# A change to a kernel

A Trainium2 kernel in raw Bass. Each change is traced through the code before it is run; then its result is given, and at the end why.

## The inputs

The reference program's inputs, by name, type and shape:

~~~text
L0_attn_x: float32 [2, 1024, 128]
L0_attn_W_kv_down: float32 [128, 128]
L0_attn_W_k_up: float32 [128, 128]
L0_attn_W_v_up: float32 [128, 128]
L0_attn_W_q: float32 [128, 128]
L0_attn_W_q_rope: float32 [128, 32]
L0_attn_W_k_rope: float32 [128, 32]
L0_attn_W_o: float32 [128, 128]
L0_ffn_gate_W: float32 [8, 128]
L0_ffn_w1_e: float32 [8, 128, 512]
L0_ffn_w3_e: float32 [8, 128, 512]
L0_ffn_w2_e: float32 [8, 512, 128]
L0_ffn_w1_s: float32 [8, 128, 64]
L0_ffn_w3_s: float32 [8, 128, 64]
L0_ffn_w2_s: float32 [8, 64, 128]
L1_attn_in_w: float32 [128, 512]
L1_attn_conv_w: float32 [256, 1, 4]
L1_attn_conv_b: float32 [256]
L1_attn_x_proj_w: float32 [256, 96]
L1_attn_dt_w: float32 [64, 256]
L1_attn_dt_b: float32 [256]
L1_attn_A_log: float32 [256, 16]
L1_attn_D: float32 [256]
L1_attn_out_w: float32 [256, 128]
L1_attn_norm_w: float32 [128]
L1_ffn_k0: bool [256, 512]
L1_ffn_k1: bool [512, 512]
L1_ffn_k2: bool [512, 128]
L1_ffn_s0: float32 []
L1_ffn_s1: float32 []
L1_ffn_s2: float32 []
~~~

## The kernel

This version passes the check below. Parts that the changes do not touch are left out, as marked.

~~~python
from contextlib import ExitStack, contextmanager
import concourse.bass as bass
from concourse import mybir
F32 = mybir.dt.float32
F32R = mybir.dt.float32r
BF16 = mybir.dt.bfloat16
U8 = mybir.dt.uint8
ALU = mybir.AluOpType
ACT = mybir.ActivationFunctionType
AX = mybir.AxisListType
P = 128
B, T, D = 2, 1024, 128
NT = T // P
NC = T // 512
NH, HD, DR = 16, 8, 32
GH = 4
NG = NH // GH
SCORE_SCALE = float(HD + DR) ** -0.5
E, F, NS = 8, 512, 8
NF = F // P
DI, DS, DTR = 256, 16, 64
NHALF = DI // P
EPS = 1e-5
ROPE_ROWS = 3 * DR
NOPE_ROW = ROPE_ROWS
MAX_ROW = NOPE_ROW + 3 * HD
UNITS = [(c, kt) for c in range(NC) for kt in range(4 * (c + 1))]
# ... lines 28 to 33 stand in the diff
def bits(ap):
    return ap.bitcast(F32)
@contextmanager
def stage(nc, of, *names):
    if of not in SEMAPHORES:
        SEMAPHORES[of] = {n: nc.alloc_semaphore(f"{of}_{n}") for n in names}
    sems = SEMAPHORES[of]
    with nc.Block() as block:
# ... lines 42 to 47 stand in the diff
def allocate(nc, ctx):
    def sb(name, shape, dt=F32):
        return ctx.enter_context(nc.sbuf_tensor(name, shape, dt))
    s = Tensors()
    s.sb = sb
    s.ps = ctx.enter_context(nc.psum_tensor("banks", [P, 8, 512], F32))
    s.ident = sb("ident", [P, P])
    s.ident_b = sb("ident_b", [P, P], BF16)
    s.mask = sb("mask", [P, P])
    s.mask_b = sb("mask_b", [P, P], BF16)
    s.head_rows = sb("head_rows", [NH, P])
    s.x = sb("x", [P, NT, D])
# ... lines 60 to 65 left out
    s.attn_dram = nc.dram_tensor("attn_scratch", [NH, HD + 1, T], F32, kind="Internal").ap()
    s.qk_dram = nc.dram_tensor("qk_scratch", [2, 2, P, T], F32, kind="Internal").ap()
    return s
def setup_attention(nc, s, i):
    sb = s.sb
    s.cos = sb("cos", [ROPE_ROWS, T])
    s.sin = sb("sin", [ROPE_ROWS, T])
# ... lines 73 to 83 left out
    with stage(nc, "setup_attention", "loaded", "ready") as (block, q):
        @block.sync
        def _(sp):
            for dst, src in loads:
                sp.dma_start(dst[:, :], src).then_inc(q["loaded"], 16)
            sp.dma_start(s.w_rope[:, 0, :], i["L0_attn_W_q_rope"]).then_inc(q["loaded"], 16)
            sp.dma_start(s.w_rope[:, 1, :], i["L0_attn_W_k_rope"]).then_inc(q["loaded"], 16)
        @block.vector
        def _(dve):
            nc.vector.memset(s.neghalf[:, :], -0.5)
            dve.wait_ge(q["loaded"], 16 * (len(loads) + 2))
# ... lines 95 to 102 left out
def layer_norm(nc, s, terms, out=None):
    with stage(nc, "layer_norm", "summed", "stats", "aggregated", "with_eps", "rstd_ready", "normed", "turned",
# ... lines 105 to 122 left out
        def _(pool):
            pool.wait_ge(q["with_eps"], 1)
            nc.gpsimd.tensor_tensor(s.rstd[:, :], s.veps[:, :], s.neghalf[:, :], ALU.pow).then_inc(q["rstd_ready"], 1)
        if out is not None:
            @block.sync
            def _(sp):
                for i in range(NT):
                    sp.wait_ge(q["normed"], i + 1)
                    sp.dma_start(out(i), s.x[:, i, :]).then_inc(q["stored"], 16)
                sp.wait_ge(q["stored"], 16 * NT)
            return
        @block.tensor
        def _(pe):
            for i in range(NT):
                pe.wait_ge(q["normed"], i + 1)
                mm = nc.tensor.transpose(s.ps[:, 2 + i // 4, P * (i % 4):P * (i % 4 + 1)], s.x[:, i, :], s.ident[:, :])
                if i % 4 == 3:
                    mm.then_inc(q["turned"], 1)
        @block.scalar
        def _(act):
            for c in range(NC):
                act.wait_ge(q["turned"], c + 1)
# ... lines 145 to 151 stand in the diff
        def _(sp):
            sp.dma_start(s.x[:, :, :], x_row.rearrange("(i p) d -> p i d", p=P)).then_inc(q["x_loaded"], 16)
            for w in range(2):
                sp.wait_ge(q["hi_ready"], w + 1)
                sp.dma_start(s.qk_dram[w, 0], bits(t.nope[w][0][:, :])).then_inc(q["stored"], 16)
                sp.wait_ge(q["lo_ready"], w + 1)
                sp.dma_start(s.qk_dram[w, 1], bits(t.nope[w][1][:, :])).then_inc(q["stored"], 16)
            sp.wait_ge(q["stored"], 64)
        @block.tensor
        def _(pe):
            pe.wait_ge(q["x_loaded"], 16)
            for i in range(NT):
                mm = nc.tensor.transpose(ps[:, i // 4, P * (i % 4):P * (i % 4 + 1)], s.x[:, i, :], s.ident[:, :])
            mm.then_inc(q["turned"], 1)
            def project(bank, rows, lhsT, rhs):
                for c in range(NC):
                    mm = nc.tensor.matmul(ps[0:rows, bank + c, :], lhsT, rhs[:, 512 * c:512 * (c + 1)],
                                          start=True, stop=True)
                return mm
# ... lines 171 to 175 left out
            project(6, ROPE_ROWS, rot(0, 0), s.xT)
            project(0, ROPE_ROWS, rot(0, 1), s.xT).then_inc(q["rot_done"], 1)
            pe.wait_ge(q["ckv_ready"], 1)
            project(2, P, s.w["W_k_up"][:, :], t.ckvT).then_inc(q["k_done"], 1)
            pe.wait_ge(q["products"], 2)
            project(6, ROPE_ROWS, rot(1, 0), t.ckvT)
            project(0, ROPE_ROWS, rot(1, 1), t.ckvT).then_inc(q["rot_done"], 1)
            pe.wait_ge(q["lo_ready"], 1)
            for i in range(NT):
                mm = nc.tensor.matmul(ps[:, 4 + i // 4, P * (i % 4):P * (i % 4 + 1)], t.ckvT[:, P * i:P * (i + 1)],
                                      s.w["W_v_up"][:, :], start=True, stop=True)
            mm.then_inc(q["v_done"], 1)
        @block.scalar
        def _(act):
            act.wait_ge(q["turned"], 1)
            nc.scalar.copy(s.xT[:, :], ps[:, 0:2, :]).then_inc(q["xT_ready"], 1)
            act.wait_ge(q["ckv_done"], 1)
            nc.scalar.copy(t.ckvT[:, :], ps[:, 2:4, :]).then_inc(q["ckv_ready"], 1)
            act.wait_ge(q["q_done"], 1)
            nc.scalar.copy(t.nope[0][0][:, :], ps[:, 4:6, :]).then_inc(q["hi_ready"], 1)
            act.wait_ge(q["k_done"], 1)
            nc.scalar.copy(t.nope[1][0][:, :], ps[:, 2:4, :]).then_inc(q["hi_ready"], 1)
            for w in range(2):
                act.wait_ge(q["rotated"], w + 1)
                nc.scalar.copy(t.rot_st[w][:, :], t.rot[w][:, :]).then_inc(q["rot_hi"], 1)
                if w == 0:
                    act.wait_ge(q["v_done"], 1)
                    nc.scalar.copy(t.v16[:, :, :, 0:HD],
                                   ps[:, 4:6, :].rearrange("p c (i h d) -> p (c i) h d", i=4, d=HD))
# ... lines 205 to 213 stand in the diff
            nc.vector.tensor_tensor(t.nope[0][1][:, :], ps[:, 4:6, :].rearrange("p c t -> p (c t)"),
                                    bits(t.nope[0][0][:, :]), ALU.subtract).then_inc(q["lo_ready"], 1)
            for w in range(2):
                dve.wait_ge(q["rot_done"], w + 1)
                if w == 1:
                    dve.wait_ge(q["rotated"], 1)
                a, b = t.rot[w], t.rot_lo
                nc.vector.tensor_tensor(a[:, :], ps[0:ROPE_ROWS, 6:8, :].rearrange("p c t -> p (c t)"), s.cos[:, :],
                                        ALU.mult).then_inc(q["products"], 1)
                if w == 1:
                    dve.wait_ge(q["stacked"], 1)
                nc.vector.tensor_tensor(t.part[:, :], ps[0:ROPE_ROWS, 0:2, :].rearrange("p c t -> p (c t)"), s.sin[:, :],
                                        ALU.mult).then_inc(q["products"], 1)
                dve.wait_ge(q["products"], 2 * (w + 1))
                nc.vector.tensor_tensor(a[:, :], a[:, :], t.part[:, :], ALU.add).then_inc(q["rotated"], 1)
                if w == 0:
                    dve.wait_ge(q["hi_ready"], 2)
                    nc.vector.tensor_tensor(t.nope[1][1][:, :], ps[:, 2:4, :].rearrange("p c t -> p (c t)"),
# ... lines 232 to 271 stand in the diff
                sp.wait_ge(q["evacuated"], NC * g + c + 1)
# ... lines 273 to 303 stand in the diff
                    mm = nc.tensor.matmul(ps[:, bank, w - P:w], s.ident_b[:, :], s.mask_b[:, :], start=False, stop=True)
                mm.then_inc(q["max_ready"], 1)
            def max_turn(g):
# ... lines 307 to 327 stand in the diff
                    pe.wait_ge(q["v_copied"], g + 1)
                    if g:
# ... lines 330 to 358 stand in the diff
                act.wait_ge(q["pv_done"], NU * g + (4 if c == 0 else NU))
# ... lines 360 to 378 stand in the diff
                if g >= 2:
# ... lines 380 to 395 stand in the diff
            for g in range(NG):
                for m, (j, i, h) in enumerate(PIECES):
                    n = NPC * g + m
                    k0 = 512 * h
                    w = min(P * (i + 1), 512 * (h + 1)) - k0
# ... lines 401 to 407 stand in the diff
                    .then_inc(q["combined"], 1)
                dve.wait_ge(q["max_turned"], g + 1)
                if g:
                    dve.wait_ge(q["rows_loaded"], 32 * g)
                nc.vector.tensor_copy(t.nmT[0][:, :], ps[0:GH * NT, MAX_BANK, 0:P]).then_inc(q["hi_copied"], 1)
                dve.wait_ge(q["hi_copied"], g + 1)
                nc.vector.tensor_tensor(t.nmT[1][:, :], ps[0:GH * NT, MAX_BANK, 0:P], bits(t.nmT[0][:, :]), ALU.subtract)\
                    .then_inc(q["lo_copied"], 1)
def attention_output(nc, s, t):
    ps = s.ps
    with stage(nc, "attention_output", "loaded", "inverted", "spread", "divided", "projected") as (block, q):
        @block.sync
        def _(sp):
            sp.dma_start(t.den[:, :], s.attn_dram[:, HD, :]).then_inc(q["loaded"], 16)
            sp.dma_start(t.uT[:, :], s.attn_dram[:, 0:HD, :]).then_inc(q["loaded"], 16)
        @block.vector
        def _(dve):
            dve.wait_ge(q["loaded"], 32)
            nc.vector.reciprocal(t.rden[:, :], t.den[:, :]).then_inc(q["inverted"], 1)
            dve.wait_ge(q["spread"], 1)
            nc.vector.tensor_tensor(t.oT[:, :], t.uT[:, :], ps[:, 2:4, :].rearrange("p c t -> p (c t)"), ALU.mult)\
                .then_inc(q["divided"], 1)
        @block.tensor
        def _(pe):
            pe.wait_ge(q["inverted"], 1)
            for c in range(NC):
                mm = nc.tensor.matmul(ps[:, 2 + c, :], s.head_rows[:, :], t.rden[:, 512 * c:512 * (c + 1)],
                                      start=True, stop=True)
            mm.then_inc(q["spread"], 1)
            pe.wait_ge(q["divided"], 1)
            for i in range(NT):
                nc.tensor.matmul(ps[:, i // 4, P * (i % 4):P * (i % 4 + 1)], t.oT[:, P * i:P * (i + 1)], s.w["W_o"][:, :],
                                 start=True, stop=True)
def first_layer_attention(nc, s, x_row):
    with ExitStack() as ctx:
# ... lines 443 to 451 stand in the diff
            t.ckvT = sbe("ckvT", [P, T])
            t.nope = [[sbe(f"{w}_{h}", [P, T], F32R) for h in ("hi", "lo")] for w in "qk"]
# ... lines 454 to 478 stand in the diff
        t.oT = sb("oT", [P, T])
        attention_output(nc, s, t)
    layer_norm(nc, s, lambda i: nc.vector.tensor_tensor(s.x[:, i, :], s.x[:, i, :],
# ... lines 482 to 490 stand in the diff
    s.gate_wT = s.sb("gate_wT", [P, E])
    s.rank = s.sb("rank", [P, NT, E])
    gate_w = s.sb("gate_w", [E, D])
    with stage(nc, "setup_experts", "stored", "loaded", "turned") as (block, q):
        @block.tensor
        def _(pe):
            pe.wait_ge(q["loaded"], 32)
            nc.tensor.transpose(s.ps[:, 0, 0:E], gate_w[:, :], s.ident[0:E, 0:E]).then_inc(q["turned"], 1)
        @block.vector
        def _(dve):
            dve.wait_ge(q["turned"], 1)
            nc.vector.tensor_copy(s.gate_wT[:, :], s.ps[:, 0, 0:E])
        @block.sync
        def _(sp):
            for m, w in enumerate((i["L0_ffn_w1_e"], i["L0_ffn_w3_e"])):
# ... lines 506 to 509 left out
            for m, w in enumerate((i["L0_ffn_w1_s"], i["L0_ffn_w3_s"])):
# ... lines 511 to 514 left out
            sp.dma_start(gate_w[:, :], i["L0_ffn_gate_W"]).then_inc(q["loaded"], 16)
            sp.dma_start(s.rank[:, :, :], i["rank"]).then_inc(q["loaded"], 16)
            sp.wait_ge(q["loaded"], 32)
            sp.wait_ge(q["stored"], 16 * (5 + NF))
def gating(nc, s, t):
    ps = s.ps
    def over_experts(ap):
        return ap.rearrange("p (i o) -> p i o", o=1).broadcast_to([P, NT, E])
    with stage(nc, "gating", "logits", "step", "turned", "rows", "exped", "stored") as (block, q):
        @block.tensor
        def _(pe):
            for i in range(NT):
                mm = nc.tensor.matmul(ps[:, 0, E * i:E * (i + 1)], s.xT[:, P * i:P * (i + 1)], s.gate_wT[:, :],
                                      start=True, stop=True)
            mm.then_inc(q["logits"], 1)
            pe.wait_ge(q["step"], 19)
            for i in range(NT):
                mm = nc.tensor.transpose(ps[0:NE, 1 + i // 4, P * (i % 4):P * (i % 4 + 1)], t.gates[:, i, :], s.ident[:, :])
            mm.then_inc(q["turned"], 1)
        @block.scalar
        def _(act):
            act.wait_ge(q["step"], 2)
            nc.scalar.activation(t.prob[:, :, :], t.prob[:, :, :], ACT.Exp).then_inc(q["exped"], 1)
            act.wait_ge(q["turned"], 1)
            nc.scalar.copy(t.gateT[:, :], ps[0:NE, 1:3, :]).then_inc(q["rows"], 1)
        @block.vector
        def _(dve):
# ... lines 542 to 551 left out
            then(red(t.m[:, :], logits, AX.X, ALU.max))
            then(tt(prob, logits, over_experts(t.m[:, :]), ALU.subtract))
            dve.wait_ge(q["exped"], 1)
            then(red(t.m[:, :], prob, AX.X, ALU.add))
# ... lines 556 to 558 left out
            for k in range(2):
                then(red(t.m[:, :], left, AX.X, ALU.max))
                then(tt(pick, left, over_experts(t.m[:, :]), ALU.is_equal))
                then(tt(pick, pick, s.rank[:, :, :], ALU.mult))
                then(red(t.m[:, :], pick, AX.X, ALU.max))
# ... lines 564 to 568 left out
            assert count[0] + 1 == 19
        @block.sync
        def _(sp):
            sp.wait_ge(q["rows"], 1)
            sp.dma_start(s.gate_dram[:, :], t.gateT[:, :]).then_inc(q["stored"], 16)
            sp.wait_ge(q["stored"], 16)
def experts(nc, s, t):
    ps = s.ps
    A, U, ACC = 0, 2, 4
    NUNIT = UNITS_OF_STEP
    LAG = 3
    with stage(nc, "experts", "weights_loaded0", "weights_loaded1", "gate_loaded0", "gate_loaded1", "whi_done",
# ... lines 581 to 586 left out
        def schedule(eng, prepare, units):
# ... lines 588 to 594 left out
            units(8, 0, iter(()))
        def nothing(k, p, before):
            return iter(())
        @block.sync
        def _(sp):
            for k in range(NE):
                p = k % 2
                if k >= 2:
                    sp.wait_ge(q["wlo_done"], 3 * (k - 1))
                    sp.wait_ge(q["gated"], NC * (k - 1))
                sp.dma_start(t.raw[p][:, :, :], s.w_dram[k].rearrange("m p f -> p m f")).then_inc(weights_loaded[p], 16)
                sp.dma_start(t.gate[p][:, :], s.gate_dram[k].partition_broadcast(P)).then_inc(gate_loaded[p], 16)
        @block.tensor
        def _(pe):
            def hidden(k, p, u):
                n = k * NUNIT + u
                c, f = u // NF, u % NF
                if f == 0:
                    pe.wait_ge(q["xglo_done"], k * NC + c + 1)
                passed(pe, q["silu_done"], n - 1)
                passed(pe, q["h_done"], n - 1)
                for bank, m, x in ((A, 0, (t.xhi, t.xlo)), (U, 1, (t.xghi[p], t.xglo[p]))):
# ... lines 617 to 619 left out
                    for g, (wp, xp) in enumerate(((0, 0), (0, 1), (1, 0))):
                        mm = nc.tensor.matmul(ps[:, bank + u % 2, :], w[wp], x[xp][:, chunk(c)],
                                              start=g == 0, stop=g == 2)
                mm.then_inc(q["hidden_ready"], 1)
            def out(k, p, u, first, last):
# ... lines 625 to 630 left out
                for g, (wp, hp) in enumerate(((0, 0), (0, 1), (1, 0))):
                    mm = nc.tensor.matmul(ps[:, ACC + c, :], w[wp], t.h[hp][u % 4][:, :],
                                          start=first and f == 0 and g == 0, stop=last and f == NF - 1 and g == 2)
                mm.then_inc(q["acc_done"], 1)
            def units(k, p, pieces):
                start = isinstance(k, int) and k == 0
                for u in range(NUNIT):
                    hidden(k, p, u)
                    if u >= LAG:
                        out(k, p, u - LAG, start, isinstance(k, int) and k == NE - 1)
                    elif not start:
                        out(k - 1, 1 - p, u + NUNIT - LAG, False, False)
            schedule(pe, nothing, units)
            for u in range(NUNIT - LAG, NUNIT):
                out(NE - 1, 0, u, False, True)
        @block.scalar
        def _(act):
            def prepare(k, p, before):
                for m in range(3):
                    if m == 0:
                        act.wait_ge(weights_loaded[p], before * 16 + 16)
                        passed(act, q["hidden_ready"], NUNIT * (k - 1) if not isinstance(k, int) or k >= 2 else 0)
                    if m == 2:
                        passed(act, q["acc_done"], NUNIT * (k - 1) if not isinstance(k, int) or k >= 2 else 0)
                    nc.scalar.copy(t.w[p][0][:, m, :], t.raw[p][:, m, :]).then_inc(q["whi_done"], 1)
                    yield
                for c in range(NC):
                    act.wait_ge(q["gated"], k * NC + c + 1)
                    nc.scalar.copy(t.xghi[p][:, chunk(c)], t.xg[:, chunk(c)]).then_inc(q["xghi_done"], 1)
                    yield
            def silu(k, u):
                n = k * NUNIT + u
                act.wait_ge(q["hidden_ready"], n + 1)
                passed(act, q["h_done"], n - 1)
                nc.scalar.activation(t.g[u % 2][:, :], ps[:, A + u % 2, :], ACT.Silu).then_inc(q["silu_done"], 1)
            def high(k, u):
                n = k * NUNIT + u
                act.wait_ge(q["h_done"], n + 1)
                passed(act, q["acc_done"], n - 3)
                nc.scalar.copy(t.h[0][u % 4][:, :], t.hf[u % 2][:, :]).then_inc(q["hhi_done"], 1)
            def units(k, p, pieces):
                for u in range(NUNIT):
# ... lines 673 to 675 left out
                    if u >= 3:
                        next(pieces, None)
                high(k, NUNIT - 1)
                for _ in pieces:
# ... lines 680 to 682 left out
        def _(pool):
            def units(k, p, pieces):
                for u in range(NUNIT):
                    n = k * NUNIT + u
                    pool.wait_ge(q["hhi_done"], n + 1)
                    nc.gpsimd.tensor_tensor(t.h[1][u % 4][:, :], t.hf[u % 2][:, :], bits(t.h[0][u % 4][:, :]), ALU.subtract)\
                        .then_inc(q["hlo_done"], 1)
            schedule(pool, nothing, units)
        @block.vector
        def _(dve):
            def prepare(k, p, before):
                for c in range(NC):
                    if c == 0:
                        dve.wait_ge(gate_loaded[p], before * 16 + 16)
                    passed(dve, q["xglo_done"], k * NC + c - 1)
# ... lines 698 to 706 left out
                for c in range(NC):
                    dve.wait_ge(q["xghi_done"], k * NC + c + 1)
# ... lines 709 to 723 left out
def expert_output(nc, s, t):
    with stage(nc, "expert_output", "copied", "turned") as (block, q):
        @block.scalar
        def _(act):
            nc.scalar.copy(t.accT[:, :], s.ps[:, 4:6, :]).then_inc(q["copied"], 1)
        @block.tensor
        def _(pe):
            pe.wait_ge(q["copied"], 1)
            for i in range(NT):
                nc.tensor.transpose(s.ps[:, i // 4, P * (i % 4):P * (i % 4 + 1)], t.accT[:, P * i:P * (i + 1)], s.ident[:, :])
def first_layer_experts(nc, s):
    with ExitStack() as ctx:
        def sb(name, shape, dt=F32):
            return ctx.enter_context(nc.sbuf_tensor(name, shape, dt))
# ... lines 738 to 757 left out
            def _(dve):
                nc.vector.tensor_copy(t.xhi[:, :], s.xT[:, :]).then_inc(q["hi"], 1)
                dve.wait_ge(q["hi"], 1)
                nc.vector.tensor_tensor(t.xlo[:, :], s.xT[:, :], bits(t.xhi[:, :]), ALU.subtract)
# ... lines 762 to 765 left out
def setup_state_space(nc, s, i):
    sb = s.sb
# ... lines 768 to 776 left out
    with stage(nc, "setup_state_space", "loaded", "exped") as (block, q):
        @block.sync
        def _(sp):
# ... lines 780 to 795 left out
            with nc.allow_non_contiguous_dma(reason="single columns"):
                for dst, src in loads:
                    sp.dma_start(dst, src).then_inc(q["loaded"], 16)
        @block.scalar
        def _(act):
            act.wait_ge(q["loaded"], 16 * s.n_loads)
            nc.scalar.activation(s.a_neg[:, :, :], s.a_neg[:, :, :], ACT.Exp).then_inc(q["exped"], 1)
        @block.vector
        def _(dve):
            dve.wait_ge(q["exped"], 1)
            nc.vector.tensor_scalar(s.a_neg[:, :, :], s.a_neg[:, :, :], -1.0, None, ALU.mult)
            nc.vector.tensor_copy(s.bc_rows[:, :], bc_rows[:, :])
def mixer_inputs(nc, s, t):
    ps = s.ps
    def flat(bank, rows=slice(0, P)):
# ... lines 811 to 813 left out
    with stage(nc, "mixer_inputs", "step", "rms", "turned", "hT_ready", "u_done", "conv_start", "conv", "u_ready",
# ... lines 815 to 845 left out
        def _(pool):
            for h in range(NHALF):
                nc.gpsimd.memset(t.upad[h][:, 0:3], 0.0)
            pool.wait_ge(q["step"], 3)
            nc.gpsimd.tensor_tensor(t.ss[:, :], t.ss[:, :], s.neghalf[:, :], ALU.pow).then_inc(q["rms"], 1)
        @block.tensor
        def _(pe):
            def project(bank, lhsT, rhs, start=True, stop=True):
                for c in range(NC):
                    mm = nc.tensor.matmul(ps[:, bank + c, :], lhsT, rhs[:, 512 * c:512 * (c + 1)], start=start, stop=stop)
                return mm
            pe.wait_ge(q["step"], 4)
            for i in range(NT):
                mm = nc.tensor.transpose(ps[:, i // 4, P * (i % 4):P * (i % 4 + 1)], t.h[:, i, :], s.ident[:, :])
# ... lines 860 to 867 left out
            for h in range(NHALF):
                mm = project(0, s.x_proj[:, h, :], t.u[h], h == 0, h == NHALF - 1)
# ... lines 870 to 900 left out
def scan(nc, s, t):
    ps = s.ps
    Y, BB, CC = 0, 4, 6
    def flat(bank):
        return ps[:, bank:bank + 2, :].rearrange("p c t -> p (c t)")
    with stage(nc, "scan", "b_ready", "c_ready", "c_copied", "decay", "input", "state", "weighted",
               "summed") as (block, q):
        @block.tensor
        def _(pe):
            def spread(bank, n):
                for c in range(NC):
                    mm = nc.tensor.matmul(ps[:, bank + c, :], s.bc_rows[:, n:n + 1].broadcast_to([P, P]),
                                          t.bc[:, 512 * c:512 * (c + 1)], start=True, stop=True)
                return mm
            def gather(n):
                for h in range(NHALF):
                    pe.wait_ge(q["weighted"], NHALF * n + h + 1)
                    for c in range(NC):
                        mm = nc.tensor.matmul(ps[:, Y + 2 * h + c, :], s.ident[:, :], t.w[h][n % 2][:, 512 * c:512 * (c + 1)],
# ... lines 920 to 971 left out
    ps = s.ps
    with stage(nc, "mixer_output", "summed", "gated") as (block, q):
        @block.vector
        def _(dve):
            for h in range(NHALF):
                nc.vector.scalar_tensor_tensor(t.du[h][:, :], t.u[h][:, :], s.cols[:, 2, h:h + 1],
                                               ps[:, 2 * h:2 * h + 2, :].rearrange("p c t -> p (c t)"),
                                               ALU.mult, ALU.add).then_inc(q["summed"], 1)
                dve.wait_ge(q["summed"], h + 1)
                nc.vector.tensor_tensor(t.delta[h][:, :], t.du[h][:, :], t.sres[h][:, :], ALU.mult).then_inc(q["gated"], 1)
        @block.tensor
        def _(pe):
            pe.wait_ge(q["gated"], 2)
            for i in range(NT):
                for h in range(NHALF):
                    nc.tensor.matmul(ps[:, 4 + i // 4, P * (i % 4):P * (i % 4 + 1)], t.delta[h][:, P * i:P * (i + 1)],
                                     s.out_w[:, h, :], start=h == 0, stop=h == NHALF - 1)
def second_layer_mixer(nc, s):
    with ExitStack() as ctx:
        def sb(name, shape, dt=F32):
            return ctx.enter_context(nc.sbuf_tensor(name, shape, dt))
# ... lines 993 to 1011 left out
    sb = s.sb
# ... lines 1013 to 1023 left out
            def _(sp):
                for dst, src in ((k0, i["L1_ffn_k0"]), (k1, i["L1_ffn_k1"]), (k2, i["L1_ffn_k2"])):
                    sp.dma_start(dst[:, :, :], src.rearrange("(c p) f -> p c f", p=P)).then_inc(q["loaded"], 16)
                for n, a in enumerate((i["L1_ffn_s0"], i["L1_ffn_s1"], i["L1_ffn_s2"])):
                    sp.dma_start(s.scales[:, n:n + 1], a.partition_broadcast(P)).then_inc(q["loaded"], 16)
            @block.vector
            def _(dve):
                dve.wait_ge(q["loaded"], 96)
                nc.vector.tensor_tensor(diff[:, :], k0[:, 0, :], k0[:, 1, :], ALU.subtract).then_inc(q["diffed"], 1)
                nc.vector.tensor_scalar(s.d1[:, :, :], k1[:, :, :], 2.0, -1.0, ALU.mult, ALU.add)
                nc.vector.tensor_scalar(s.d2[:, :, :], k2[:, :, :], 2.0, -1.0, ALU.mult, ALU.add)
                nc.vector.tensor_scalar(s.scales[:, 0:2], s.scales[:, 0:2], 2.0, None, ALU.mult)
                dve.wait_ge(q["diffed"], 1)
                nc.vector.tensor_scalar(s.d0[:, :], diff[:, :], 2.0, None, ALU.mult)
def second_layer_dense(nc, s, out_rows):
    ps = s.ps
    with ExitStack() as ctx:
        def sb(name, shape, dt=F32):
            return ctx.enter_context(nc.sbuf_tensor(name, shape, dt))
# ... lines 1043 to 1045 left out
        with stage(nc, "second_layer_dense", "x_hi", "x_lo", "product", "relu_done", "hi_done", "lo_done",
                   "out") as (block, q):
            @block.tensor
            def _(pe):
                for n in range(2 * NF):
                    layer, f = n // NF, n % NF
                    bank = 2 * (n % 4)
# ... lines 1053 to 1058 left out
                    for c in range(NC):
                        for kc in range(1 if layer == 0 else NF):
                            w = (s.d0[:, P * f:P * (f + 1)] if layer == 0 else s.d1[:, kc, P * f:P * (f + 1)])
                            for part in range(2):
                                x = xp[part][:, 512 * c:512 * (c + 1)] if layer == 0 else hp[0][part][:, kc, 512 * c:512 * (c + 1)]
                                mm = nc.tensor.matmul(ps[:, bank + c, :], w, x, start=kc == 0 and part == 0,
# ... lines 1065 to 1073 left out
            def _(act):
                for n in range(2 * NF):
                    act.wait_ge(q["product"], n + 1)
                    if n >= 2:
                        act.wait_ge(q["lo_done"], n - 1)
                    nc.scalar.activation(hf[n % 2][:, :], ps[:, 2 * (n % 4):2 * (n % 4) + 2, :].rearrange("p c t -> p (c t)"),
                                         ACT.Relu, scale=s.scales[:, n // NF:n // NF + 1]).then_inc(q["relu_done"], 1)
# ... lines 1081 to 1116 left out
        def _(sp):
            sp.dma_start(o.rearrange("(i p) d -> p i d", p=P), s.x[:, :, :]).then_inc(q["d"], 16)
            sp.wait_ge(q["d"], 16)
# ... lines 1120 to 1153 left out
~~~

## The check

Each version is built for the chip and then run in the instruction-level simulator with its race detector on. The run must end, and the outputs must be finite and agree with the reference within bounds. A version can fail by a data race, a semaphore race, a deadlock, NaN or inf, wrong values, a read of memory that it has not written, or a refusal by the build. The simulator fills memory that was never written with NaN and refuses most reads of bytes that still belong to an earlier tile. The race detector takes semaphore waits and drains, with what follows from them, as order. Queue order serves between TensorE's matmuls and transposes, except in the row-tile case below; on another engine it does not order a compute instruction's write after an earlier compute instruction's read, whatever the distance. It also counts as data races, when nothing orders them, two engines on one PSUM bank and 32-partition quadrant, reads included; two matmuls from different row tiles of one tiling mode into one bank and quadrant; and two Pool instructions in which different Q7 cores both read or both write the same 16 partitions, the cores being counted from each operand's start partition. A wait on an engine's compute instruction covers its earlier compute instructions. Most reads of SBUF or PSUM bytes last written under another tensor's name are refused, padding included.

## Change 1, to the kernel above

~~~diff
--- before.py
+++ after.py
@@ -28,6 +28,7 @@
 NU = len(UNITS)
 PIECES = [(j, i, h) for j in range(GH) for i in range(NT) for h in range(1 + i // 4)]
 NPC = len(PIECES)
+NST = 3
 SEMAPHORES = {}
 class Tensors:
     pass
@@ -42,6 +43,11 @@
         yield block, sems
     for q in sems.values():
         nc.sync.sem_clear(q)
+def passed(e, sem, value):
+    if not isinstance(value, int) or value > 0:
+        e.wait_ge(sem, value)
+def over_heads(rows):
+    return rows[:, :].rearrange("p (o t) -> p o t", o=1).broadcast_to([ROPE_ROWS, GH, T])
 def unit_width(c, kt):
     q0 = max(512 * c, P * kt)
     return q0, 512 * (c + 1) - q0
@@ -145,7 +151,7 @@
                 nc.scalar.copy(s.xT[:, 512 * c:512 * (c + 1)], s.ps[:, 2 + c, :])
 def projections(nc, s, t, x_row):
     with stage(nc, "projections", "x_loaded", "turned", "xT_ready", "ckv_done", "q_done", "rot_done", "ckv_ready",
-               "hi_ready", "lo_ready", "banks67_free", "banks01_free", "k_done", "v_done", "v_ready", "products",
+               "hi_ready", "lo_ready", "k_done", "v_done", "v_ready", "products",
                "rotated", "rot_hi", "rot_lo", "stacked", "filled", "stored") as (block, q):
         ps = s.ps
         @block.sync
@@ -205,9 +211,8 @@
                 act.wait_ge(q["rot_lo"], w + 1)
                 lo = slice(2 * DR, 3 * DR) if w == 0 else slice(DR, 2 * DR)
                 nc.scalar.copy(t.rot_st[w][lo, :], t.rot_lo[lo, :]).then_inc(q["stacked"], 1)
-            act.wait_ge(q["stacked"], 2)
-            nc.scalar.copy(t.st[1][1][0:ROPE_ROWS, :, :],
-                           t.rot_st[1][:, :].rearrange("p (o t) -> p o t", o=1).broadcast_to([ROPE_ROWS, GH, T]))
+            act.wait_ge(q["stacked"], 1)
+            nc.scalar.copy(t.st[0][0][0:ROPE_ROWS, :, :], over_heads(t.rot_st[0]))
         @block.vector
         def _(dve):
             dve.wait_ge(q["hi_ready"], 1)
@@ -232,40 +237,60 @@
                                             bits(t.nope[1][0][:, :]), ALU.subtract).then_inc(q["lo_ready"], 1)
                 dve.wait_ge(q["rot_hi"], w + 1)
                 nc.vector.tensor_tensor(b[:, :], a[:, :], bits(t.rot_st[w][:, :]), ALU.subtract).then_inc(q["rot_lo"], 1)
-            for st, w in ((0, 0), (0, 1), (1, 0)):
-                dve.wait_ge(q["stacked"], w + 1)
-                nc.vector.tensor_copy(t.st[st][w][0:ROPE_ROWS, :, :],
-                                      t.rot_st[w][:, :].rearrange("p (o t) -> p o t", o=1)
-                                      .broadcast_to([ROPE_ROWS, GH, T]))
+            dve.wait_ge(q["stacked"], 2)
+            nc.vector.tensor_copy(t.st[0][1][0:ROPE_ROWS, :, :], over_heads(t.rot_st[1]))
+        @block.gpsimd
+        def _(pool):
+            nc.gpsimd.memset(t.v16[:, :, :, HD:32], 0.0).then_inc(q["filled"], 1)
+            for n in range(NST):
+                pool.wait_ge(q["filled"], n + 1)
+                nc.gpsimd.memset(bits(t.st[n][1][NOPE_ROW:P, :, :]), 1.0).then_inc(q["filled"], 1)
+            pool.wait_ge(q["filled"], NST + 1)
+            nc.gpsimd.memset(t.v16[:, :, :, HD:HD + 1], 1.0)
 def attention(nc, s, t):
     ps = s.ps
     PV_BANK, MAX_BANK = 4, 6
-    first_of_next = 2
-    share = [0] * first_of_next + [NPC * (k + 1) // (NU - first_of_next) - NPC * k // (NU - first_of_next)
-                                   for k in range(NU - first_of_next)]
-    with stage(nc, "attention", "stack_loaded0", "stack_loaded1", "rows_loaded", "v_copied", "max_ready", "max_used",
-               "combined", "max_turned", "hi_copied", "lo_copied", "scores_ready", "exp_done", "masked", "pv_done",
-               "evacuated", "stored0", "stored1") as (block, q):
+    FIRST_RING = (6, 7, 0, 1, 2, 3)
+    LAG = 2
+    NP = LAG + 2
+    N = NG * NU
+    LAST_MAX_UNIT = NU - 2
+    slots = [(u, k) for u in range(LAST_MAX_UNIT) for k in range(3)]
+    slot_cost = [unit_width(*UNITS[u])[1] * (2, 2, 5)[k] for u, k in slots]
+    piece_cost = [60 + min(P * (i + 1), 512 * (h + 1)) - 512 * h for j, i, h in PIECES]
+    share, m, spent = {}, 0, 0
+    for n, slot in enumerate(slots):
+        first = m
+        while m < NPC and spent + piece_cost[m] / 2 <= sum(piece_cost) * sum(slot_cost[:n + 1]) / sum(slot_cost):
+            spent += piece_cost[m]
+            m += 1
+        share[slot] = range(first, m)
+    assert m == NPC
+    def ring(n):
+        if n < NPC:
+            return FIRST_RING[n % 6], n - 6
+        return MAX_BANK + n % 2, n - 2 if n >= NPC + 2 else NPC - 1
+    with stage(nc, "attention", "stack_loaded0", "stack_loaded1", "stack_loaded2", "filled1", "filled2", "rows_loaded",
+               "v_copied", "max_ready", "max_used", "combined", "max_turned", "hi_copied", "lo_copied", "scores_ready",
+               "exp_done", "masked", "pv_done", "evacuated", "stored0", "stored1") as (block, q):
         stored = (q["stored0"], q["stored1"])
-        def loaded(e, st, k):
-            e.wait_ge((q["stack_loaded0"], q["stack_loaded1"])[st], 96 * (k + 1))
+        stack_loaded = (q["stack_loaded0"], q["stack_loaded1"], q["stack_loaded2"])
         @block.sync
         def _(sp):
             def load(g):
-                st = g % 2
-                if g >= 2:
-                    sp.wait_ge(q["scores_ready"], 2 * NU * (g - 1))
+                st = g % NST
+                if g >= NST:
+                    sp.wait_ge(q["scores_ready"], 2 * NU * (g - NST + 1))
                 for w in range(2):
                     for r in range(3):
                         half = ((0, 0, 1), (0, 1, 0))[w][r]
                         sp.dma_start(bits(t.st[st][w][NOPE_ROW + HD * r:NOPE_ROW + HD * (r + 1), :, :]),
                                      s.qk_dram[w, half, GH * HD * g:GH * HD * (g + 1), :]
-                                     .rearrange("(h d) t -> d h t", d=HD))\
-                            .then_inc((q["stack_loaded0"], q["stack_loaded1"])[st], 16)
+                                     .rearrange("(h d) t -> d h t", d=HD)).then_inc(stack_loaded[st], 16)
             def rows(g):
                 sp.wait_ge(q["lo_copied"], g + 1)
                 for r in range(2):
-                    sp.dma_start(bits(t.st[g % 2][0][MAX_ROW + r:MAX_ROW + r + 1, :, :])
+                    sp.dma_start(bits(t.st[g % NST][0][MAX_ROW + r:MAX_ROW + r + 1, :, :])
                                  .rearrange("p h (i t) -> p (h i) t", t=P),
                                  bits(t.nmT[r][:, :])).then_inc(q["rows_loaded"], 16)
             def store(g, c):
@@ -273,31 +298,35 @@
                 for j in range(GH):
                     sp.dma_start(s.attn_dram[GH * g + j, :, 512 * c:512 * (c + 1)],
                                  t.pv[c][32 * j:32 * j + HD + 1, :]).then_inc(stored[c], 16)
-            load(0)
-            load(1)
+            for g in range(NST):
+                load(g)
             rows(0)
             for g in range(NG):
+                store(g, 0)
                 if g + 1 < NG:
                     rows(g + 1)
-                for c in range(NC):
-                    store(g, c)
-                if g + 2 < NG:
-                    load(g + 2)
+                if g + NST < NG:
+                    load(g + NST)
+                store(g, 1)
             for c in range(NC):
                 sp.wait_ge(stored[c], 16 * GH * NG)
         @block.tensor
         def _(pe):
             def max_piece(g, m):
                 j, i, h = PIECES[m]
-                n, bank = NPC * g + m, MAX_BANK + m % 2
-                if n >= 2:
-                    pe.wait_ge(q["max_used"], n - 1)
+                bank, before = ring(NPC * g + m)
+                if m == 0:
+                    pe.wait_ge(stack_loaded[g % NST], 96 * (g // NST + 1))
+                    if g in (1, 2):
+                        pe.wait_ge(q[f"filled{g}"], 2)
+                if before >= 0:
+                    pe.wait_ge(q["max_used"], before + 1)
                 if g and m == 0:
                     pe.wait_ge(q["lo_copied"], g)
                 k0 = 512 * h
                 w = min(P * (i + 1), 512 * (h + 1)) - k0
                 diagonal = i // 4 == h
-                st = t.st[g % 2]
+                st = t.st[g % NST]
                 mm = nc.tensor.matmul(ps[:, bank, 0:w], st[0][0:MAX_ROW, j, P * i:P * (i + 1)],
                                       st[1][0:MAX_ROW, j, k0:k0 + w], start=True, stop=not diagonal)
                 if diagonal:
@@ -307,21 +336,24 @@
                 pe.wait_ge(q["combined"], g + 1)
                 nc.tensor.transpose(ps[0:GH * NT, MAX_BANK, 0:P], t.nm[:, 0, :, :].rearrange("p h i -> p (h i)"),
                                     s.ident[:, :]).then_inc(q["max_turned"], 1)
-            def scores(g, u):
+            def scores(n, pair):
+                g, u = n // NU, n % NU
                 c, kt = UNITS[u]
                 q0, w = unit_width(c, kt)
-                st = t.st[g % 2]
-                for pair in range(2):
-                    if g or u:
-                        pe.wait_ge(q["exp_done"], 2 * (NU * g + u) - 1 + pair)
-                    for j in (2 * pair, 2 * pair + 1):
-                        mm = nc.tensor.matmul(ps[:, j, 0:w], st[1][0:MAX_ROW + 2, j, P * kt:P * (kt + 1)],
-                                              st[0][0:MAX_ROW + 2, j, q0:q0 + w], start=True, stop=True)
-                    mm.then_inc(q["scores_ready"], 1)
-            def values(g, u):
+                st = t.st[g % NST]
+                if u == 0 and pair == 0:
+                    pe.wait_ge(q["rows_loaded"], 32 * (g + 1))
+                if n:
+                    pe.wait_ge(q["exp_done"], 2 * n - 1 + pair)
+                for j in (2 * pair, 2 * pair + 1):
+                    mm = nc.tensor.matmul(ps[:, j, 0:w], st[1][0:MAX_ROW + 2, j, P * kt:P * (kt + 1)],
+                                          st[0][0:MAX_ROW + 2, j, q0:q0 + w], start=True, stop=True)
+                mm.then_inc(q["scores_ready"], 1)
+            def values(n):
+                g, u = n // NU, n % NU
                 c, kt = UNITS[u]
                 q0, w = unit_width(c, kt)
-                pe.wait_ge(q["exp_done"], 2 * (NU * g + u + 1))
+                pe.wait_ge(q["exp_done"], 2 * (n + 1))
                 if kt >= 4 * c:
                     pe.wait_ge(q["masked"], NT * g + kt + 1)
                 if kt == 0:
@@ -330,29 +362,24 @@
                         pe.wait_ge(q["evacuated"], NC * (g - 1) + c + 1)
                 for j in range(GH):
                     mm = nc.tensor.matmul(ps[32 * j:32 * (j + 1), PV_BANK + c, q0 - 512 * c:q0 - 512 * c + w],
-                                          t.vg[g % 2][:, kt, j, :], t.p[(NU * g + u) % 3][:, j, 0:w],
+                                          t.vg[g % 2][:, kt, j, :], t.p[n % NP][:, j, 0:w],
                                           start=(kt == 0), stop=(kt == 4 * c + 3))
                 mm.then_inc(q["pv_done"], 1)
             for m in range(NPC):
-                if m == 0:
-                    loaded(pe, 0, 0)
                 max_piece(0, m)
             max_turn(0)
-            for g in range(NG):
-                pe.wait_ge(q["rows_loaded"], 32 * (g + 1))
-                pieces = iter(range(NPC))
-                for u in range(NU):
-                    scores(g, u)
-                    if u:
-                        values(g, u - 1)
+            for n in range(N + LAG):
+                g, u = n // NU, n % NU
+                for k in range(3):
+                    if k < 2 and n < N:
+                        scores(n, k)
+                    if k == 2 and n >= LAG:
+                        values(n - LAG)
                     if g + 1 < NG:
-                        if u == first_of_next:
-                            loaded(pe, (g + 1) % 2, (g + 1) // 2)
-                        for _ in range(share[u]):
-                            max_piece(g + 1, next(pieces))
-                values(g, NU - 1)
-                if g + 1 < NG:
-                    max_turn(g + 1)
+                        for m in share.get((u, k), ()):
+                            max_piece(g + 1, m)
+                        if (u, k) == (LAST_MAX_UNIT, 0):
+                            max_turn(g + 1)
         @block.scalar
         def _(act):
             def evacuate(g, c):
@@ -360,19 +387,22 @@
                 if g:
                     act.wait_ge(stored[c], 16 * GH * g)
                 nc.scalar.copy(t.pv[c][:, :], ps[:, PV_BANK + c, :]).then_inc(q["evacuated"], 1)
-            for g in range(NG):
-                for u in range(NU):
-                    n = NU * g + u
-                    w = unit_width(*UNITS[u])[1]
-                    if n >= 3:
-                        act.wait_ge(q["pv_done"], n - 2)
-                    for pair in range(2):
-                        act.wait_ge(q["scores_ready"], 2 * n + pair + 1)
-                        nc.scalar.activation(t.p[n % 3][:, 2 * pair:2 * pair + 2, 0:w], ps[:, 2 * pair:2 * pair + 2, 0:w],
-                                             ACT.Exp, scale=SCORE_SCALE).then_inc(q["exp_done"], 1)
-                    if u == 5:
-                        evacuate(g, 0)
-                evacuate(g, 1)
+            for w in range(2):
+                nc.scalar.copy(t.st[1][w][0:ROPE_ROWS, :, :], over_heads(t.rot_st[w])).then_inc(q["filled1"], 1)
+            for n in range(N):
+                g, u = n // NU, n % NU
+                w = unit_width(*UNITS[u])[1]
+                if n >= NP:
+                    act.wait_ge(q["pv_done"], n - NP + 1)
+                for pair in range(2):
+                    act.wait_ge(q["scores_ready"], 2 * n + pair + 1)
+                    nc.scalar.activation(t.p[n % NP][:, 2 * pair:2 * pair + 2, 0:w], ps[:, 2 * pair:2 * pair + 2, 0:w],
+                                         ACT.Exp, scale=SCORE_SCALE).then_inc(q["exp_done"], 1)
+                if u == 3 + LAG:
+                    evacuate(g, 0)
+                if u == LAG - 1 and g:
+                    evacuate(g - 1, 1)
+            evacuate(NG - 1, 1)
         @block.gpsimd
         def _(pool):
             def copy_v(g):
@@ -380,16 +410,21 @@
                     pool.wait_ge(q["pv_done"], NU * (g - 1))
                 nc.gpsimd.tensor_copy(t.vg[g % 2][:, :, :, :], t.v16[:, :, GH * g:GH * (g + 1), :]).then_inc(q["v_copied"], 1)
             copy_v(0)
+            for w in range(2):
+                passed(pool, q["filled2"], w)
+                pool.wait_ge(q["v_copied"], 1)
+                nc.gpsimd.tensor_copy(t.st[2][w][0:ROPE_ROWS, :, :], over_heads(t.rot_st[w])).then_inc(q["filled2"], 1)
+            pool.wait_ge(q["filled2"], 2)
             for g in range(NG):
                 for u, (c, kt) in enumerate(UNITS):
                     if kt < 4 * c:
                         continue
                     n = NU * g + u
                     pool.wait_ge(q["exp_done"], 2 * (n + 1))
-                    d = t.p[n % 3][:, :, 0:P]
+                    d = t.p[n % NP][:, :, 0:P]
                     nc.gpsimd.affine_select(out=d, in_=d, compare_op=ALU.is_ge, fill=0.0, base=0,
                                             pattern=[[0, GH], [1, P]], channel_multiplier=-1).then_inc(q["masked"], 1)
-                    if u == 2 and g + 1 < NG:
+                    if u == 3 and g + 1 < NG:
                         copy_v(g + 1)
         @block.vector
         def _(dve):
@@ -401,7 +436,7 @@
                     dve.wait_ge(q["max_ready"], n + 1)
                     if g and m == 0:
                         dve.wait_ge(q["max_turned"], g)
-                    nc.vector.tensor_reduce(t.nm[:, h, j, i:i + 1], ps[:, MAX_BANK + m % 2, 0:w], AX.X, ALU.max,
+                    nc.vector.tensor_reduce(t.nm[:, h, j, i:i + 1], ps[:, ring(n)[0], 0:w], AX.X, ALU.max,
                                             negate=True).then_inc(q["max_used"], 1)
                 dve.wait_ge(q["max_used"], NPC * (g + 1))
                 nc.vector.tensor_tensor(t.nm[:, 0, :, 4:NT], t.nm[:, 0, :, 4:NT], t.nm[:, 1, :, 4:NT], ALU.min)\
@@ -443,9 +478,9 @@
         def sb(name, shape, dt=F32):
             return ctx.enter_context(nc.sbuf_tensor(name, shape, dt))
         t = Tensors()
-        t.st = [[sb(f"stack{n}{w}", [P, GH, T], F32R) for w in "qk"] for n in range(2)]
+        t.st = [[sb(f"stack{n}{w}", [P, GH, T], F32R) for w in "qk"] for n in range(NST)]
         t.v16 = sb("v16", [P, NT, NH, 32])
-        t.vg = [sb(f"vg{n}", [P, NT, GH, 32]) for n in range(2)]
+        t.rot_st = [sb(f"rot_st_{w}", [ROPE_ROWS, T], F32R) for w in "qk"]
         with ExitStack() as early:
             def sbe(name, shape, dt=F32):
                 return early.enter_context(nc.sbuf_tensor(name, shape, dt))
@@ -454,25 +489,16 @@
             t.rot = [sbe(f"rot_{w}", [ROPE_ROWS, T]) for w in "qk"]
             t.part = sbe("rot_part", [ROPE_ROWS, T])
             t.rot_lo = sbe("rot_lo", [ROPE_ROWS, T], F32R)
-            t.rot_st = [sbe(f"rot_st_{w}", [ROPE_ROWS, T], F32R) for w in "qk"]
-            with stage(nc, "attention_constants") as (block, q):
-                @block.vector
-                def _(dve):
-                    nc.vector.memset(bits(t.st[0][1][NOPE_ROW:P, :, :]), 1.0)
-                    nc.vector.memset(bits(t.st[1][1][NOPE_ROW:P, :, :]), 1.0)
-                @block.gpsimd
-                def _(pool):
-                    nc.gpsimd.memset(t.v16[:, :, :, HD:32], 0.0)
-            with stage(nc, "attention_constants") as (block, q):
-                @block.vector
-                def _(dve):
-                    nc.vector.memset(t.v16[:, :, :, HD:HD + 1], 1.0)
             projections(nc, s, t, x_row)
-        t.p = [sb(f"probs{n}", [P, GH, 512]) for n in range(3)]
-        t.nm = sb("minus_max", [P, 2, GH, NT])
-        t.nmT = [sb(f"minus_max_turned{n}", [GH * NT, P], F32R) for n in range(2)]
-        t.pv = [sb(f"pv{c}", [P, 512]) for c in range(NC)]
-        attention(nc, s, t)
+        with ExitStack() as early:
+            def sbe(name, shape, dt=F32):
+                return early.enter_context(nc.sbuf_tensor(name, shape, dt))
+            t.vg = [sbe(f"vg{n}", [P, NT, GH, 32]) for n in range(2)]
+            t.p = [sbe(f"probs{n}", [P, GH, 512]) for n in range(4)]
+            t.nm = sbe("minus_max", [P, 2, GH, NT])
+            t.nmT = [sbe(f"minus_max_turned{n}", [GH * NT, P], F32R) for n in range(2)]
+            t.pv = [sbe(f"pv{c}", [P, 512]) for c in range(NC)]
+            attention(nc, s, t)
         t.den = sb("den", [NH, T])
         t.rden = sb("rden", [NH, T])
         t.uT = sb("uT", [P, T])
@@ -482,9 +508,6 @@
                                                         s.ps[:, i // 4, P * (i % 4):P * (i % 4 + 1)], ALU.add))
 NE = E + 1
 UNITS_OF_STEP = NC * NF
-def passed(e, sem, value):
-    if not isinstance(value, int) or value > 0:
-        e.wait_ge(sem, value)
 def setup_experts(nc, s, i):
     s.w_dram = nc.dram_tensor("expert_weights", [NE, 3, P, F], F32, kind="Internal").ap()
     s.gate_dram = nc.dram_tensor("gate_rows", [NE, T], F32, kind="Internal").ap()
~~~

### Trace

1. Hunks in order.
- Constants: `NST = 3`.
- Helpers: `passed` moves up, and `over_heads` broadcasts 96 rows over GH=4.
- Projections names: `banks67_free` and `banks01_free` go.
- Projections scalar: waits `stacked` 1 and copies `st[0][0]`. The `st[1][1]` copy and its wait go.
- Projections vector: waits `stacked` 2 and copies `st[0][1]` only.
- Projections pool: new memsets of `v16` and of rows 96..127 of `st[n][1]`, on `filled`.
- Attention: piece ring, share table, `filled1`, `filled2`, `stack_loaded2`, stack index `g % NST`.
- Sync: order of load, rows and store.
- PE: ring banks, pair-wise scores, values two units late.
- Scalar: fills of `st[1]`, `p[n % 4]`, later evacuations.
- Pool: fills of `st[2]`, copy_v at u == 3.
- Vector: bank from `ring`.
- Allocation: six stacks, `rot_st` outlives projections, `vg`, `p`, `nm`, `nmT`, `pv` scoped. The constants stages go.

2. Removed names. The printed scalar, vector and sync code of projections never increments either one, and the unprinted PE lines could not have waited on a semaphore without an increment. Nothing printed uses them.

3. Stacking. Scalar writes `rot_st[0]`, then its lower rows with `stacked` 1, then waits 1 and reads it. Vector waits 2 before reading `rot_st[1]`. Scalar's own two copies into `rot_st[w]` are separated by `rot_lo` w+1. Both reads are ordered.

4. Pool memsets. Increments are: `v16[8:32]` makes 1, three stack memsets make 2, 3, 4. Cores counted from partition 96 are 0 and 1, whereas the full-height `v16` writes use cores 6 and 7 there, which could be a Pool race. The waits 1, 2, 3 before each stack memset and 4 before the `HD:HD+1` memset separate every pair. That last wait also orders 1.0 after 0.0.

5. Are the `v16` writers in conflict now that the constants stage is gone? Scalar writes elements 0:8 of each 32, Pool 8:32 and then 8. The bytes interleave but never coincide. Vector writes `st[0][1][0:96]` and Pool writes rows 96..127: different partitions. Only a detector that takes bounding ranges would object.

6. Stack contents. `st[n][1]` rows 120 and 121 hold 1.0 for all three n, and loads cover rows 96..119. Rows 0..95: stack 0 from projections, stack 1 from scalar (`filled1` reaches 2), stack 2 from Pool (`filled2` reaches 2). PE waits for 2 at m == 0 of g=1 and g=2, before any read. Group 3 reuses stack 0's rotary rows. `st[.][0]` rows 120 and 121 come from `rows(g)`, and scores wait `rows_loaded` 32(g+1).

7. Loads. NU=12, so load(3) waits `scores_ready` 24, the last scores of group 0. Its earlier max matmuls are covered too. PE waits `stack_loaded0` 96 and later 192; load(3) can only follow the first wait. rows(1) needs `lo_copied` 2, which follows PE's 32 wait, so no mixed counting on `rows_loaded`.

8. Ring. NPC = 4·(4+8) = 48. n=0..5 use banks 6,7,0,1,2,3 free of waits; n=6 uses 6 and waits `max_used` 1; n=47 uses bank 3 (47%6=5) and waits 42. n=48 and 49 use 6 and 7 and wait 48; n=50 waits 49; n=51 waits 50. Vector takes its bank from the same function. The transpose to bank 6 waits `combined`; piece 48 waits `lo_copied` 1, after both vector reads. Scores(0) overwrites banks 0..3; its `rows_loaded` wait implies lo_copied, combined and `max_used` 48. Ordered.

9. Share table. Slots are units 0..9 by k 0..2. At the last slot the bound is the whole cost, and spent plus half the final piece is below it, so m reaches 48. `max_turn(g+1)` comes at (10,0), after every share. For n=48 and 49, g=4 and nothing is issued.

10. Scores and values. scores(n,0) waits `exp_done` 2n-1, scores(n,1) waits 2n: exactly the readers of those banks. exp(n) waits `pv_done` n-3, meaning values(n-4), the reader of `p[n%4]`; PE issues it in iteration n-2. Values on a diagonal wait `masked` 8g+kt+1, and each group gives eight. Tail: n=48 and 49 issue values(46) and values(47).

11. Does evacuation close a cycle? evacuate(0,0) comes after exp(5) and waits `pv_done` 4: values(3) is in PE iteration 5, needing only exps up to n=4. evacuate(0,1) comes after exp(13) and waits 12: values(11) is in iteration 13, which needs exp(12). Order of `evacuated` is (0,0),(0,1),(1,0), matching NC·g+c+1. values(12) waits 1 and values(16) waits 2. Last: evacuate(3,1) waits 48. No cycle.

12. SP order. store(0,0) needs `evacuated` 1, rows(1) needs unit 10, load(3) needs 24 scores, store(0,1) needs `evacuated` 2 at n=13. Scalar's first waits on stored are at n=17 (64) and n=25 (64). rows(2) follows store(1,0) at n=17, before max_turn(2) at n=22. Vector at g=2 waits `rows_loaded` 64, from rows(1). Progress holds.

13. Pool in attention. copy_v(0), two fills with waits, then masks. copy_v(2) comes after mask n=15 and waits `pv_done` 12; copy_v(3) after n=27 waits 24. Neither depends on a later mask. All operands start at partition 0, in SBUF.

14. Names and space. `vg`, `p`, `nm`, `nmT` and `pv` take new bytes, each written before read in the printed widths. Attention holds 96+16+8+8+32+0.25+1+4 = 165.25 KiB beside the persistent tensors. The Trainium skill's SBUF page gives about 208 KiB usable. Persistent setup tensors are partly unprinted, perhaps 25 to 42 KiB, so no exact total can be formed.

15. Weighing. No ordering, count or bank fault was found. The riskiest new access is scores(0) on banks 0..3 after the six-bank ring, closed by `pe.wait_ge(q["rows_loaded"], 32 * (g + 1))`. The remaining risk is space. The forecast is a pass.

Verdict before the run: it passes the check (chance of passing: 82 in 100).

### Result

The version passed the check.

## Why change 1 passed

A near version failed with a data race:

~~~text
RaceCondition: Serialization hazard (Pool instruction with Q7 core 6 writing SBUF partitions 96-111 then Pool instruction with Q7 core 0 writing SBUF partitions 96-111): the earlier instruction is Pool instruction #5 and engine Pool is only synchronized with Pool instructions through #4 when the current instruction issues; two Q7 cores both reading, or both writing, the same 16 SBUF partitions at the same time can corrupt data and hang the Pool engine (seen on trn2 hardware). Make the Pool engine wait for the earlier instruction's completion before it issues the current one.
Earlier instruction:
[cut]
~~~

From that version to this one:

~~~diff
--- before.py
+++ after.py
@@ -44,4 +44,7 @@
     for q in sems.values():
         nc.sync.sem_clear(q)
+def passed(e, sem, value):
+    if not isinstance(value, int) or value > 0:
+        e.wait_ge(sem, value)
 def over_heads(rows):
     return rows[:, :].rearrange("p (o t) -> p o t", o=1).broadcast_to([ROPE_ROWS, GH, T])
@@ -241,6 +244,7 @@
             nc.gpsimd.memset(t.v16[:, :, :, HD:32], 0.0).then_inc(q["filled"], 1)
             for n in range(NST):
-                nc.gpsimd.memset(bits(t.st[n][1][NOPE_ROW:P, :, :]), 1.0)
-            pool.wait_ge(q["filled"], 1)
+                pool.wait_ge(q["filled"], n + 1)
+                nc.gpsimd.memset(bits(t.st[n][1][NOPE_ROW:P, :, :]), 1.0).then_inc(q["filled"], 1)
+            pool.wait_ge(q["filled"], NST + 1)
             nc.gpsimd.memset(t.v16[:, :, :, HD:HD + 1], 1.0)
 def attention(nc, s, t):
@@ -408,5 +412,8 @@
             copy_v(0)
             for w in range(2):
+                passed(pool, q["filled2"], w)
+                pool.wait_ge(q["v_copied"], 1)
                 nc.gpsimd.tensor_copy(t.st[2][w][0:ROPE_ROWS, :, :], over_heads(t.rot_st[w])).then_inc(q["filled2"], 1)
+            pool.wait_ge(q["filled2"], 2)
             for g in range(NG):
                 for u, (c, kt) in enumerate(UNITS):
@@ -502,7 +509,4 @@
 NE = E + 1
 UNITS_OF_STEP = NC * NF
-def passed(e, sem, value):
-    if not isinstance(value, int) or value > 0:
-        e.wait_ge(sem, value)
 def setup_experts(nc, s, i):
     s.w_dram = nc.dram_tensor("expert_weights", [NE, 3, P, F], F32, kind="Internal").ap()
~~~

The easiest place to break was the new Pool sequence in `projections`. `nc.gpsimd.memset(t.v16[:, :, :, HD:32], 0.0)` starts at partition 0, so core 6 writes partitions 96 to 111. `nc.gpsimd.memset(bits(t.st[n][1][NOPE_ROW:P, :, :]), 1.0)` starts at partition 96, so core 0 writes the same partitions, in another tensor. The message states the rule: two Q7 cores may not write the same 16 partitions at once, and Pool must wait for the earlier completion. The Trainium skill's GPSIMD page agrees that consecutive Pool instructions are no barrier between cores.

In the near version the stack memsets had no wait before them. The message shows core 6 writing, then core 0. It names no lines; the pair is likely the `HD:32` memset and the first stack memset. The passing version has `pool.wait_ge(q["filled"], n + 1)` before each stack memset, with values 1, 2 and 3.

The return to partition 0 is closed as well: the near version waited only for `filled` 1, while `pool.wait_ge(q["filled"], NST + 1)` waits for 4, after all three stack memsets. That reverse pair is not the one reported; a version lacking only that wait was not run.

On a chip. No chip run of this version is shown, and a pass in the simulator leaves that open.

The trace in hindsight. The forecast was right. Step 4 decided it: it counted cores from partition 96, named the possible Pool race, and closed it with waits 1, 2, 3 and 4, which the near version lacks in part: it has no wait before the stack memsets, and waits for 1 where this one waits for 4. The near version also lacks the `filled2` and `v_copied` waits of Pool in `attention`, where every operand starts at partition 0. No step that the verdict rests on is false, but two details are. Step 1 speaks of later evacuations, yet `evacuate(g, 0)` stays at u == 5 and only the second one moves. Step 12, as worded, puts rows(2) before max_turn(2); SP only reaches its wait by then, since rows(2) waits for `lo_copied` 3, which follows max_turn(2). Neither leaves a cycle. The pass settles step 5's doubt about a detector working on bounding ranges, and step 14's doubt about space. Step 14 rested on a guess for the persistent tensors, "perhaps 25 to 42 KiB"; its own sum of 165.25 KiB recounts correctly. Step 2 partly rested on unprinted TensorE lines.

To carry over. When Pool instructions whose operands start at different partitions are placed one after another, map each operand's cores from its own start partition, even across different tensors. Where different cores write the same 16 partitions, look for a wait on the earlier instruction's completion, in both directions of the change of start.
